# Reordering the output matmuls of the adapter feed-forward so that the base projection is issued before the wait for the adapter activations

A Trainium2 kernel in raw Bass, reviewed for correctness before it was run.

## The reference

~~~python
import numpy as np
import jax
import jax.numpy as jnp
def _softmax(x, axis=-1):
    return jax.nn.softmax(x, axis=axis)
def _gelu(x):
    return jax.nn.gelu(x, approximate=True)
def _silu(x):
    return jax.nn.silu(x)
def _sigmoid(x):
    return jax.nn.sigmoid(x)
def _layernorm(x, axis=-1, eps=1e-05):
    m = jnp.mean(x, axis=axis, keepdims=True)
    v = jnp.var(x, axis=axis, keepdims=True)
    return (x - m) / jnp.sqrt(v + eps)
def _scatter_add(tgt, idx, src, axis=0):
    return tgt.at[idx].add(src)
def _segment_sum(src, seg, n):
    return jax.ops.segment_sum(src, seg, n)
kernel_name = 'mk_macaron_d2_jaxref_r8_441be5'
def setup_inputs(seed: int=0):
    np.random.seed(seed)
    _w = jnp.asarray
    def _L0_attn_setup():
        import jax, jax.numpy as jnp
        import numpy as np
        DIM = 128
        HEADS = 16
        THS = 0.5
        C = float(np.e) * float(np.sqrt(1.0 / DIM))
        def _pm_c(key, shape):
            return jnp.where(jax.random.bernoulli(key, 0.5, shape), C, -C).astype(jnp.float32)
        key = jax.random.key(seed)
        ks = jax.random.split(key, 7)
        b, n = (2, 256)
        return {'x': jax.random.normal(ks[0], (b, n, DIM), jnp.float32), 'qkv_weight': _pm_c(ks[1], (3 * DIM, DIM)), 'qkv_weight_mask': jax.random.normal(ks[2], (3 * DIM, DIM), jnp.float32), 'out_weight': _pm_c(ks[3], (DIM, DIM)), 'out_weight_mask': jax.random.normal(ks[4], (DIM, DIM), jnp.float32), 'out_bias': _pm_c(ks[5], (DIM,)), 'out_bias_mask': jax.random.normal(ks[6], (DIM,), jnp.float32)}
    _L0_attn_in = _L0_attn_setup()
    def _L0_ffn_setup():
        import jax, jax.numpy as jnp
        import numpy as np
        E = 8
        D = 128
        DO = 128
        R = 64
        H = 32
        B, T = (8, 256)
        key = jax.random.key(seed)
        ks = jax.random.split(key, 12)
        s = lambda k, shape, fan: jax.random.normal(k, shape, jnp.float32) / np.sqrt(fan)
        return {'x': jax.random.normal(ks[0], (B, T, D), jnp.float32), 'W_base': s(ks[1], (D, DO), D), 'b_base': jnp.zeros((DO,), jnp.float32), 'Wd1': s(ks[2], (E, D, H), D), 'bd1': jnp.zeros((E, H), jnp.float32), 'Wd2': s(ks[3], (E, H, D), H), 'bd2': jnp.zeros((E, D), jnp.float32), 'Wa_down': s(ks[4], (E, D, R), D), 'ba_down': jnp.zeros((E, R), jnp.float32), 'Wa_up': s(ks[5], (E, R, DO), R), 'ba_up': jnp.zeros((E, DO), jnp.float32)}
    _L0_ffn_in = _L0_ffn_setup()
    def _L1_attn_setup():
        import jax, jax.numpy as jnp
        import numpy as np
        from jax import lax
        B, L, D, N, DT_RANK = (2, 256, 128, 16, 64)
        def _scan_op(l, r):
            g_l, h_l = l
            g_r, h_r = r
            return (g_l * g_r, g_r * h_l + h_r)
        key = jax.random.key(seed)
        ks = jax.random.split(key, 8)
        x = jax.random.normal(ks[0], (B, L, D), dtype=jnp.float32)
        conv_kernel = jax.random.normal(ks[1], (3, 1, D), dtype=jnp.float32) * (1.0 / np.sqrt(3.0))
        A_log = jnp.log(jnp.repeat(jnp.arange(1, N + 1, dtype=jnp.float32)[None, :], D, axis=0))
        W_bc = jax.random.normal(ks[2], (D, 2 * N), dtype=jnp.float32) * (1.0 / np.sqrt(D))
        b_bc = jnp.zeros((2 * N,), dtype=jnp.float32)
        Dcoeff = jnp.ones((D,), dtype=jnp.float32)
        W_dt = jax.random.normal(ks[3], (D, DT_RANK), dtype=jnp.float32) * (1.0 / np.sqrt(D))
        b_dt = jnp.zeros((DT_RANK,), dtype=jnp.float32)
        W_dtp = jax.random.normal(ks[4], (DT_RANK, D), dtype=jnp.float32) * (1.0 / np.sqrt(DT_RANK))
        u01 = jax.random.uniform(ks[5], (D,), dtype=jnp.float32, minval=0.001, maxval=0.1)
        b_dtp = u01 + jnp.log(1.0 - jnp.exp(-u01))
        return {'x': x, 'conv_kernel': conv_kernel, 'A_log': A_log, 'W_bc': W_bc, 'b_bc': b_bc, 'Dcoeff': Dcoeff, 'W_dt': W_dt, 'b_dt': b_dt, 'W_dtp': W_dtp, 'b_dtp': b_dtp}
    _L1_attn_in = _L1_attn_setup()
    def _L1_ffn_setup():
        import jax, jax.numpy as jnp
        import numpy as np
        H = 128
        I = 4 * H
        E = 8
        K = 2
        B, S = (2, 128)
        STD = 0.02 / np.sqrt(H)
        key = jax.random.key(seed)
        ks = jax.random.split(key, 8)
        x = jax.random.normal(ks[0], (B, S, H), dtype=jnp.float32)
        gate_w = jax.random.normal(ks[1], (H, E), dtype=jnp.float32) * STD
        bias = jnp.zeros((E,), dtype=jnp.float32)
        up_w = jax.random.normal(ks[2], (E, H, I), dtype=jnp.float32) * STD
        up_b = jnp.zeros((E, I), dtype=jnp.float32)
        down_w = jax.random.normal(ks[3], (E, I, H), dtype=jnp.float32) * STD
        down_b = jnp.zeros((E, H), dtype=jnp.float32)
        sw_up = jax.random.normal(ks[4], (H, I), dtype=jnp.float32) * STD
        sb_up = jnp.zeros((I,), dtype=jnp.float32)
        sw_down = jax.random.normal(ks[5], (I, H), dtype=jnp.float32) * STD
        sb_down = jnp.zeros((H,), dtype=jnp.float32)
        return {'x': x, 'gate_w': gate_w, 'bias': bias, 'up_w': up_w, 'up_b': up_b, 'down_w': down_w, 'down_b': down_b, 'sw_up': sw_up, 'sb_up': sb_up, 'sw_down': sw_down, 'sb_down': sb_down}
    _L1_ffn_in = _L1_ffn_setup()
    _d = {'L0_attn_x': _L0_attn_in['x'], 'L0_attn_qkv_weight': _L0_attn_in['qkv_weight'], 'L0_attn_qkv_weight_mask': _L0_attn_in['qkv_weight_mask'], 'L0_attn_out_weight': _L0_attn_in['out_weight'], 'L0_attn_out_weight_mask': _L0_attn_in['out_weight_mask'], 'L0_attn_out_bias': _L0_attn_in['out_bias'], 'L0_attn_out_bias_mask': _L0_attn_in['out_bias_mask'], 'L0_ffn_W_base': _L0_ffn_in['W_base'], 'L0_ffn_b_base': _L0_ffn_in['b_base'], 'L0_ffn_Wd1': _L0_ffn_in['Wd1'], 'L0_ffn_bd1': _L0_ffn_in['bd1'], 'L0_ffn_Wd2': _L0_ffn_in['Wd2'], 'L0_ffn_bd2': _L0_ffn_in['bd2'], 'L0_ffn_Wa_down': _L0_ffn_in['Wa_down'], 'L0_ffn_ba_down': _L0_ffn_in['ba_down'], 'L0_ffn_Wa_up': _L0_ffn_in['Wa_up'], 'L0_ffn_ba_up': _L0_ffn_in['ba_up'], 'L1_attn_conv_kernel': _L1_attn_in['conv_kernel'], 'L1_attn_A_log': _L1_attn_in['A_log'], 'L1_attn_W_bc': _L1_attn_in['W_bc'], 'L1_attn_b_bc': _L1_attn_in['b_bc'], 'L1_attn_Dcoeff': _L1_attn_in['Dcoeff'], 'L1_attn_W_dt': _L1_attn_in['W_dt'], 'L1_attn_b_dt': _L1_attn_in['b_dt'], 'L1_attn_W_dtp': _L1_attn_in['W_dtp'], 'L1_attn_b_dtp': _L1_attn_in['b_dtp'], 'L1_ffn_gate_w': _L1_ffn_in['gate_w'], 'L1_ffn_bias': _L1_ffn_in['bias'], 'L1_ffn_up_w': _L1_ffn_in['up_w'], 'L1_ffn_up_b': _L1_ffn_in['up_b'], 'L1_ffn_down_w': _L1_ffn_in['down_w'], 'L1_ffn_down_b': _L1_ffn_in['down_b'], 'L1_ffn_sw_up': _L1_ffn_in['sw_up'], 'L1_ffn_sb_up': _L1_ffn_in['sb_up'], 'L1_ffn_sw_down': _L1_ffn_in['sw_down'], 'L1_ffn_sb_down': _L1_ffn_in['sb_down']}
    _x0 = _d['L0_attn_x']
    _d['L0_attn_x'] = jax.random.normal(jax.random.fold_in(jax.random.key(seed), 1), (8, 512, 128), dtype=_x0.dtype)
    del _x0
    return _d
def reference(L0_attn_x, L0_attn_qkv_weight, L0_attn_qkv_weight_mask, L0_attn_out_weight, L0_attn_out_weight_mask, L0_attn_out_bias, L0_attn_out_bias_mask, L0_ffn_W_base, L0_ffn_b_base, L0_ffn_Wd1, L0_ffn_bd1, L0_ffn_Wd2, L0_ffn_bd2, L0_ffn_Wa_down, L0_ffn_ba_down, L0_ffn_Wa_up, L0_ffn_ba_up, L1_attn_conv_kernel, L1_attn_A_log, L1_attn_W_bc, L1_attn_b_bc, L1_attn_Dcoeff, L1_attn_W_dt, L1_attn_b_dt, L1_attn_W_dtp, L1_attn_b_dtp, L1_ffn_gate_w, L1_ffn_bias, L1_ffn_up_w, L1_ffn_up_b, L1_ffn_down_w, L1_ffn_down_b, L1_ffn_sw_up, L1_ffn_sb_up, L1_ffn_sw_down, L1_ffn_sb_down):
    def _L0_attn_ref(x, qkv_weight, qkv_weight_mask, out_weight, out_weight_mask, out_bias, out_bias_mask):
        import jax, jax.numpy as jnp
        import numpy as np
        DIM = 128
        HEADS = 16
        THS = 0.5
        C = float(np.e) * float(np.sqrt(1.0 / DIM))
        def _pm_c(key, shape):
            return jnp.where(jax.random.bernoulli(key, 0.5, shape), C, -C).astype(jnp.float32)
        b, n, _ = x.shape
        h, d = (HEADS, DIM // HEADS)
        dt = x.dtype
        g_qkv = (jax.nn.sigmoid(qkv_weight_mask) > THS).astype(dt)
        qkv = jnp.einsum('bnk,ok->bno', x, g_qkv * qkv_weight)
        qkv = qkv.reshape(b, n, 3, h, d)
        q, k, v = (jnp.transpose(qkv[:, :, i], (0, 2, 1, 3)) for i in range(3))
        scale = DIM ** (-0.5)
        dots = jnp.einsum('bhid,bhjd->bhij', q, k) * scale
        attn = jax.nn.softmax(dots, axis=-1)
        out = jnp.einsum('bhij,bhjd->bhid', attn, v)
        out = jnp.transpose(out, (0, 2, 1, 3)).reshape(b, n, h * d)
        g_w = (jax.nn.sigmoid(out_weight_mask) > THS).astype(dt)
        g_b = (jax.nn.sigmoid(out_bias_mask) > THS).astype(dt)
        out = jnp.einsum('bnk,ok->bno', out, g_w * out_weight) + g_b * out_bias
        return out
    def _L0_ffn_ref(x, W_base, b_base, Wd1, bd1, Wd2, bd2, Wa_down, ba_down, Wa_up, ba_up):
        import jax, jax.numpy as jnp
        import numpy as np
        E = 8
        D = 128
        DO = 128
        R = 64
        H = 32
        B, T = (8, 256)
        base = jnp.einsum('btd,do->bto', x, W_base) + b_base
        h = jax.nn.relu(jnp.einsum('btd,edh->ebth', x, Wd1) + bd1[:, None, None, :])
        recon = jnp.einsum('ebth,ehd->ebtd', h, Wd2) + bd2[:, None, None, :]
        losses = jnp.mean((recon - x[None]) ** 2, axis=(2, 3))
        idx = jnp.argmin(losses, axis=0)
        a = jax.nn.relu(jnp.einsum('btd,bdr->btr', x, Wa_down[idx]) + ba_down[idx][:, None, :])
        adapter_out = jnp.einsum('btr,bro->bto', a, Wa_up[idx]) + ba_up[idx][:, None, :]
        return base + adapter_out
    def _L1_attn_ref(x, conv_kernel, A_log, W_bc, b_bc, Dcoeff, W_dt, b_dt, W_dtp, b_dtp):
        import jax, jax.numpy as jnp
        import numpy as np
        from jax import lax
        B, L, D, N, DT_RANK = (2, 256, 128, 16, 64)
        def _scan_op(l, r):
            g_l, h_l = l
            g_r, h_r = r
            return (g_l * g_r, g_r * h_l + h_r)
        u = lax.conv_general_dilated(x, conv_kernel, window_strides=(1,), padding='SAME', dimension_numbers=('NWC', 'WIO', 'NWC'), feature_group_count=D)
        u = jax.nn.silu(u)
        Acoeff = -jnp.exp(A_log)
        BC = u @ W_bc + b_bc
        Bcoeff, Ccoeff = jnp.split(BC, 2, axis=-1)
        dt = (u @ W_dt + b_dt) @ W_dtp + b_dtp
        dt = jnp.log1p(jnp.exp(dt))
        alpha = jnp.exp(jnp.einsum('dn,bld->bldn', Acoeff, dt))
        beta = jnp.einsum('bln,bld,bld->bldn', Bcoeff, x, dt)
        _, hs = lax.associative_scan(_scan_op, (alpha, beta), axis=1)
        y = jnp.einsum('bln,bldn->bld', Ccoeff, hs)
        y = y + x * Dcoeff[None, None, :]
        return y
    def _L1_ffn_ref(x, gate_w, bias, up_w, up_b, down_w, down_b, sw_up, sb_up, sw_down, sb_down):
        import jax, jax.numpy as jnp
        import numpy as np
        H = 128
        I = 4 * H
        E = 8
        K = 2
        B, S = (2, 128)
        STD = 0.02 / np.sqrt(H)
        b, s, h = x.shape
        xf = x.reshape(-1, h)
        T = xf.shape[0]
        scores = jax.nn.sigmoid(xf @ gate_w + bias)
        top_scores, top_idx = jax.lax.top_k(scores, K)
        top_scores = top_scores / (jnp.sum(top_scores, axis=-1, keepdims=True) + 1e-06)
        w = jnp.zeros((T, E), dtype=xf.dtype).at[jnp.arange(T)[:, None], top_idx].add(top_scores)
        up = jnp.einsum('th,ehi->tei', xf, up_w) + up_b
        hact = jax.nn.gelu(up, approximate=False)
        eo = jnp.einsum('tei,eih->teh', hact, down_w) + down_b
        combined = jnp.einsum('teh,te->th', eo * 0.1, w)
        shared = (jax.nn.gelu(xf @ sw_up + sb_up, approximate=False) @ sw_down + sb_down) * 0.1
        out = (shared + combined).reshape(b, s, h)
        out = out / (jnp.max(jnp.abs(out), axis=-1, keepdims=True) + 1e-06)
        return out
    x = L0_attn_x
    x = x + 0.5 * _L0_ffn_ref(_layernorm(x, axis=-1), L0_ffn_W_base, L0_ffn_b_base, L0_ffn_Wd1, L0_ffn_bd1, L0_ffn_Wd2, L0_ffn_bd2, L0_ffn_Wa_down, L0_ffn_ba_down, L0_ffn_Wa_up, L0_ffn_ba_up)
    x = x + _L0_attn_ref(_layernorm(x, axis=-1), L0_attn_qkv_weight, L0_attn_qkv_weight_mask, L0_attn_out_weight, L0_attn_out_weight_mask, L0_attn_out_bias, L0_attn_out_bias_mask)
    x = x + 0.5 * _L0_ffn_ref(_layernorm(x, axis=-1), L0_ffn_W_base, L0_ffn_b_base, L0_ffn_Wd1, L0_ffn_bd1, L0_ffn_Wd2, L0_ffn_bd2, L0_ffn_Wa_down, L0_ffn_ba_down, L0_ffn_Wa_up, L0_ffn_ba_up)
    x = x + 0.5 * _L1_ffn_ref(_layernorm(x, axis=-1), L1_ffn_gate_w, L1_ffn_bias, L1_ffn_up_w, L1_ffn_up_b, L1_ffn_down_w, L1_ffn_down_b, L1_ffn_sw_up, L1_ffn_sb_up, L1_ffn_sw_down, L1_ffn_sb_down)
    x = x + _L1_attn_ref(_layernorm(x, axis=-1), L1_attn_conv_kernel, L1_attn_A_log, L1_attn_W_bc, L1_attn_b_bc, L1_attn_Dcoeff, L1_attn_W_dt, L1_attn_b_dt, L1_attn_W_dtp, L1_attn_b_dtp)
    x = x + 0.5 * _L1_ffn_ref(_layernorm(x, axis=-1), L1_ffn_gate_w, L1_ffn_bias, L1_ffn_up_w, L1_ffn_up_b, L1_ffn_down_w, L1_ffn_down_b, L1_ffn_sw_up, L1_ffn_sb_up, L1_ffn_sw_down, L1_ffn_sb_down)
    return x
_drawn_inputs = setup_inputs
def setup_inputs(seed=0):
    import zlib
    import numpy as np
    out = dict(_drawn_inputs(seed))
    spreads = {'L0_ffn_b_base': (0.0, 0.1),
     'L0_ffn_bd1': (0.0, 0.1),
     'L0_ffn_bd2': (0.0, 0.1),
     'L0_ffn_ba_down': (0.0, 0.1),
     'L0_ffn_ba_up': (0.0, 0.1),
     'L1_attn_b_bc': (0.0, 0.322),
     'L1_attn_Dcoeff': (1.0, 0.2),
     'L1_attn_b_dt': (0.0, 0.8),
     'L1_ffn_bias': (0.0, 0.1),
     'L1_ffn_up_b': (0.0, 0.8),
     'L1_ffn_down_b': (0.0, 0.1),
     'L1_ffn_sb_up': (0.0, 0.8),
     'L1_ffn_sb_down': (0.0, 0.1)}
    factors = {'L1_ffn_up_w': 25.652, 'L1_ffn_down_w': 8.0, 'L1_ffn_sw_up': 8.0, 'L1_ffn_sw_down': 8.0}
    for name, (base, spread) in spreads.items():
        noise = np.random.default_rng([zlib.crc32(name.encode()), seed]).standard_normal(out[name].shape)
        drawn = base * np.exp(spread * noise) if base else spread * noise
        out[name] = jnp.asarray(drawn.astype(out[name].dtype))
    for name, factor in factors.items():
        out[name] = (out[name] * factor).astype(out[name].dtype)
    return out
~~~

## The kernel before

This version passed the check below.

Parts that the change does not touch are left out, as marked.

~~~python
from collections import namedtuple
from contextlib import ExitStack
import concourse.bass as bass
from concourse import mybir
ALU = mybir.AluOpType
ACT = mybir.ActivationFunctionType
AX = mybir.AxisListType
F32 = mybir.dt.float32
BF16 = mybir.dt.bfloat16
P = 128
NB, L, D = 8, 512, 128
NC = L // P
EPS = 1e-5
def record(**named):
    return namedtuple("Record", named)(**named)
def over_sequences(eng, step):
    step(0, None, 0)
    with eng.Fori(0, NB // 2 - 1) as i:
        step(2 * i + 1, 2 * i, 1)
        step(2 * i + 2, 2 * i + 1, 0)
    step(NB - 1, NB - 2, 1)
    step(None, NB - 1, 0)
# ... lines 23 to 105 left out
def normalise(dve, g, b, out, rstd_ready):
# ... lines 107 to 110 left out
    return last
E0, H0, R0 = 8, 32, 64
HALF = E0 // 2
WSEL = R0 + D + 1
BIAS_ROWS = 96
LOSSCOL = P + D + 1
S_AT = 384
XT_RING = 3
def adapter_weights(block, ctx, nc, g, w, ins, sem):
# ... lines 120 to 127 left out
    w2 = ctx.enter_context(nc.sbuf_tensor("aw_w2", [P, 2, D], F32))
    w2T = ctx.enter_context(nc.sbuf_tensor("aw_w2T", [P, 2, P], F32))
    block_mask = ctx.enter_context(nc.sbuf_tensor("aw_block", [P, HALF, H0], F32))
    base_row = ctx.enter_context(nc.sbuf_tensor("aw_base", [1, D], F32))
    base_at = ctx.enter_context(nc.sbuf_tensor("aw_base_at", [R0 + 1, D], F32))
    junk = ctx.enter_context(nc.sbuf_tensor("aw_junk", [P, E0], F32))
    bd1 = ctx.enter_context(nc.sbuf_tensor("aw_bd1", [BIAS_ROWS, E0 * H0], F32))
    bd1_rest = ctx.enter_context(nc.sbuf_tensor("aw_bd1_rest", [64, E0 * H0], F32))
    pT = ctx.enter_context(nc.psum_tensor("aw_pT", [P, 2, 512], F32))
    pW = ctx.enter_context(nc.psum_tensor("aw_pW", [P, 2, 512], F32))
    pB = ctx.enter_context(nc.psum_tensor("aw_pB", [P, 2, 512], F32))
    @block.sync
    def _(sp):
        sp.dma_start(w2[:, :, :], ins["L0_ffn_Wd2"].rearrange("(g e) h d -> (e h) g d", g=2)).then_inc(ld, 16)
        sp.dma_start(w.wd1[:, :, :], ins["L0_ffn_Wd1"].rearrange("e d h -> d e h")).then_inc(ld, 16)
        sp.dma_start(w.sel[:, :, 0:R0], ins["L0_ffn_Wa_down"].rearrange("e d r -> d e r")).then_inc(ld, 16)
        sp.dma_start(w.wbase[:, :], ins["L0_ffn_W_base"]).then_inc(ld, 16)
    @block.scalar
    def _(act):
        act.wait_ge(mk, 1)
        act.dma_start(w.sel[0:R0, :, R0:R0 + D], ins["L0_ffn_Wa_up"].rearrange("e r o -> r e o")).then_inc(ld2, 16)
        act.dma_start(w.sel[R0:R0 + 1, :, R0:R0 + D], ins["L0_ffn_ba_up"].rearrange("(a e) o -> a e o", a=1)
                      ).then_inc(ld2, 16)
        act.dma_start(w.sel[0:R0, :, R0 + D], ins["L0_ffn_ba_down"].rearrange("e r -> r e"),
                      allow_slow_non_contiguous=True).then_inc(ld2, 16)
        for k in range(3):
            act.dma_start(bd1[32 * k:32 * k + 1, :], ins["L0_ffn_bd1"].rearrange("(a e) h -> a (e h)", a=1)
                          ).then_inc(ld2, 16)
        act.dma_start(w.b2T[:, :], ins["L0_ffn_bd2"].rearrange("e d -> d e"),
                      allow_slow_non_contiguous=True).then_inc(ld2, 16)
        act.dma_start(base_at[R0:R0 + 1, :], ins["L0_ffn_b_base"].rearrange("(a o) -> a o", a=1)).then_inc(ld2, 16)
    @block.gpsimd
    def _(pool):
        pool.memset(bd1[:, :], 0.0)
        pool.memset(w.sel[:, :, R0:WSEL], 0.0).then_inc(mk, 1)
        pool.memset(w.ones3[:, :], 1.0)
        pool.memset(block_mask[:, :, :], 1.0)
        pool.memset(w.expert_mask[:, :, :], 0.0).then_inc(mk, 1)
        pool.wait_ge(mk, 2)
        pool.affine_select(out=block_mask[:, :, :], in_=block_mask[:, :, :], compare_op=ALU.is_ge, fill=0.0,
                           base=0, pattern=[[-H0, HALF], [0, H0]], channel_multiplier=1).then_inc(mk, 1)
        pool.wait_ge(mk, 3)
        pool.affine_select(out=block_mask[:, :, :], in_=block_mask[:, :, :], compare_op=ALU.is_ge, fill=0.0,
                           base=H0 - 1, pattern=[[H0, HALF], [0, H0]], channel_multiplier=-1).then_inc(mk, 1)
        pool.wait_ge(mk, 4)
        for half in range(2):
            last = pool.tensor_copy(w.expert_mask[:, half, half * HALF:(half + 1) * HALF], block_mask[:, :, 0])
        last.then_inc(mk, 1)
        pool.iota(w.down_count[:, :], pattern=[[1, E0]], base=-E0, channel_multiplier=0,
                  allow_small_or_imprecise_dtypes=True).then_inc(mk, 1)
    @block.tensor
    def _(pe):
        pe.wait_ge(g.consts_made, 3)
        pe.wait_ge(ld, 64)
        for half in range(2):
            last = pe.transpose(pT[:, half, 0:P], w2[:, half, :], g.identf[:, :])
        last.then_inc(tr, 1)
        pe.wait_ge(cp, 1)
        pe.wait_ge(ld2, 128)
        for half in range(2):
            pe.matmul(pW[:, half, 0:P], w2T[:, half, :], w2T[:, half, :], start=True, stop=True)
            last = pe.matmul(pB[:, half, 0:E0], w2T[:, half, :], w.b2T[:, :], start=True, stop=True)
        last.then_inc(mm, 1)
    @block.vector
    def _(dve):
        dve.wait_ge(ld, 64)
        dve.wait_ge(ld2, 128)
        dve.wait_ge(mk, 6)
        dve.tensor_copy(w.bd1_parts[:, :], bd1[:, :]).then_inc(bp, 1)
        dve.wait_ge(bp, 1)
        dve.tensor_tensor(bd1_rest[:, :], bd1[0:64, :], w.bd1_parts[0:64, :], ALU.subtract).then_inc(bp, 1)
        dve.wait_ge(bp, 2)
        dve.tensor_copy(w.bd1_parts[0:64, :], bd1_rest[:, :]).then_inc(bp, 1)
        dve.wait_ge(bp, 3)
        dve.tensor_tensor(w.bd1_parts[0:32, :], bd1_rest[0:32, :], w.bd1_parts[0:32, :], ALU.subtract)
        dve.tensor_tensor(w.sel[R0:R0 + 1, :, R0:R0 + D], w.sel[R0:R0 + 1, :, R0:R0 + D],
                          base_at[R0:R0 + 1, :].rearrange("p (a o) -> p a o", a=1).broadcast_to([1, E0, D]), ALU.add)
        dve.wait_ge(tr, 1)
        dve.tensor_copy(w2T[:, :, :], pT[:, :, 0:P]).then_inc(cp, 1)
        for half in range(2):
            x_cols = slice(P, P + D) if half == 0 else slice(0, D)
            dve.tensor_scalar(w.loss[:, half, x_cols], w2[:, half, :], -2.0, None, ALU.mult)
        dve.tensor_scalar(w.b2_slope[:, :], w.b2T[:, :], -2.0, None, ALU.mult)
        dve.scalar_tensor_tensor(out=w.b2_const[:, :], in0=w.b2T[:, :], scalar=float(L), in1=w.b2T[:, :],
                                 op0=ALU.mult, op1=ALU.mult)
        dve.wait_ge(mm, 1)
        for half in range(2):
            h_cols = slice(0, P) if half == 0 else slice(D + 1, LOSSCOL)
            one = P + D if half == 0 else D
            dve.tensor_tensor(w.loss[:, half, h_cols], pW[:, half, 0:P],
                              block_mask[:, :, :].rearrange("p e h -> p (e h)"), ALU.mult)
            dve.tensor_tensor_reduce(junk[:, :], pB[:, half, 0:E0], w.expert_mask[:, half, :], 2.0, 0.0,
                                     ALU.mult, ALU.add, w.loss[:, half, one:one + 1]).then_inc(st, 1)
            dve.wait_ge(st, half + 1)
def adapter_ffn(nc, g, w, sem, tag, rows=None, lead=None, ins=None, ahead=None, experts=None, places=None):
    s = record(**{n: sem(f"{tag}_{n}") for n in (
        "var", "rstd", "ones", "xn_ready", "xT_done", "xT_ready", "h_done", "h_ready", "gram_done", "score_ready",
        "loss_done",
        "adapter_ready", "a_done", "a_ready", "y_done", "y_free", "pick", "score")})
    with ExitStack() as ctx:
        def sb(name, shape):
            return ctx.enter_context(nc.sbuf_tensor(f"{tag}_{name}", shape, F32))
        def ps(name, shape):
            return ctx.enter_context(nc.psum_tensor(f"{tag}_{name}", shape, F32))
        hx = [sb(f"hx{i}", [P, NC, 2 * P + D + 1]) for i in range(2)]
        xT = [sb(f"xT{i}", [P, L]) for i in range(XT_RING)]
        x_sum = [sb(f"x_sum{i}", [P, 1]) for i in range(2)]
        picked = [sb(f"picked{i}", [P, WSEL]) for i in range(2)]
        aT = [sb(f"aT{i}", [R0 + 1, L]) for i in range(2)]
        junk = sb("junk", [P, 2, LOSSCOL])
        part = sb("part", [P, 2])
        score = sb("score", [P, E0])
        small = sb("small", [P, 4, E0])
        pT = ps("pT", [P, NC, P])
        pH = [ps(f"pH{i}", [P, 2, 2 * P]) for i in range(2)]
        pG = [ps(f"pG{i}", [P, 512]) for i in range(2)]
        pS = pG[1][:, S_AT:S_AT + E0]
        pR = ps("pR", [P, NC, P])
        pR_flat = pR[:, :, :].rearrange("p c t -> p (c t)")
        pA = ps("pA", [P, 512])
        pY = ps("pY", [P, NC, D])
        x_cols = slice(P, P + D)
        one_col = slice(P + D, P + D + 1)
        gram_cols = [slice(0, LOSSCOL), slice(P, P + LOSSCOL)]
        h_cols = [slice(0, P), slice(P + D + 1, 2 * P + D + 1)]
        block = ctx.enter_context(nc.Block())
        def over_steps(step):
            for b in range(NB):
                step(b, b - 1 if b else None, b % 2)
            step(None, NB - 1, 0)
        behind = rows if rows is not None else lead
        def has_next(b, ahead):
            return b is not None and (not isinstance(b, int) or b + ahead < NB)
        @block.sync
        def _(sp):
            if rows is not None:
                load_shared(sp, rows, ins)
                load_scan_weights(sp, ahead, ins)
                load_biases(sp, experts, ins)
            if lead is not None:
                fill_sorted(sp, places)
                sp.wait_ge(lead.s.ones, 1)
                write_stacks(sp, lead, 0)
                for group in range(GROUPS):
                    load_stacks(sp, lead, 0, group)
        @block.gpsimd
        def _(pool):
            def ones():
                for i in range(2):
                    pool.memset(hx[i][:, :, one_col], 1.0)
                    last = pool.memset(aT[i][:, :], 1.0)
                last.then_inc(s.ones, 1)
            take_rstd(pool, g, s.var, s.rstd, ones)
            if lead is not None:
                make_empty_row(pool, places)
            if rows is not None:
                make_moe_constants(pool, experts)
                for b in range(NB):
                    take_scale(pool, g, rows.t, b)
            if lead is not None:
                attention_lead_pool(pool, g, lead)
        @block.tensor
        def _(pe):
            pe.wait_ge(s.ones, 1)
            def transpose(b, par):
                pe.wait_ge(s.xn_ready, b + 1)
                for c in range(NC):
                    last = pe.transpose(pT[:, c, :], hx[par][:, c, x_cols], g.identf[:, :])
                last.then_inc(s.xT_done, 1)
            def transpose_rows(b):
                r = rows.s
                pe.wait_ge(r.xn_ready, b + 1)
                if b > 0:
                    pe.wait_ge(r.logit_taken, b)
                for c in range(NC):
                    last = pe.transpose(pR[:, c, :], experts.rows[:, b * NC + c, 0:D], g.identf[:, :])
                last.then_inc(r.xT_done, 1)
            def row_logits(b):
                r = rows.s
                pe.wait_ge(r.w_in, 32)
                pe.wait_ge(r.xT_ready, b + 1)
                for c in range(NC):
                    last = pe.matmul(pR_flat[:, c * E1:(c + 1) * E1], rows.xT_all[:, b, c * P:(c + 1) * P], rows.gate[:, :],
                                     start=True, stop=True)
                last.then_inc(r.logit_done, 1)
            def step(new, old, par):
                if new is not None:
                    pe.wait_ge(s.xT_ready, new + 1)
                    for c in range(NC):
                        pe.matmul(pH[c // 2][:, c % 2, :], w.ones3[:, :], w.bd1_parts[:, :], start=True, stop=False)
                        last = pe.matmul(pH[c // 2][:, c % 2, :], xT[new % XT_RING][:, c * P:(c + 1) * P],
                                         w.wd1[:, :, :].rearrange("d e h -> d (e h)"), start=False, stop=True)
                        if c % 2:
                            last.then_inc(s.h_done, 1)
                    if has_next(new, 1):
                        transpose(new + 1, 1 - par)
                    if rows is not None and new > 2:
                        transpose_rows(new - 3)
                    if lead is not None and new > 2:
                        attention_lead_pe(pe, g, w, lead, pR, new - 3)
                    pe.wait_ge(s.h_ready, 2 * new + 2)
                    if new > 0:
                        pe.wait_ge(s.pick, (3 + E0 - 1) * (new - 1) + 1)
                    for half in range(2):
                        for c in range(NC):
                            last = pe.matmul(pG[half][:, 0:LOSSCOL], hx[par][:, c, h_cols[half]],
                                      hx[par][:, c, gram_cols[half]], start=(c == 0), stop=(c == NC - 1))
                    last.then_inc(s.gram_done, 1)
                if old is not None:
                    pe.wait_ge(s.adapter_ready, old + 1)
                    pe.matmul(pA[0:R0, :], picked[1 - par][:, 0:R0], xT[old % XT_RING][:, :],
                              start=True, stop=True).then_inc(s.a_done, 1)
                if new is not None:
                    if rows is not None and new > 2:
                        row_logits(new - 3)
                if old is not None:
                    pe.wait_ge(s.a_ready, old + 1)
                    pe.wait_ge(s.y_free, old + 1)
                    for c in range(NC):
                        pe.matmul(pY[:, c, :], xT[old % XT_RING][:, c * P:(c + 1) * P], w.wbase[:, :],
                                  start=True, stop=False)
                        last = pe.matmul(pY[:, c, :], aT[1 - par][:, c * P:(c + 1) * P],
                                         picked[1 - par][0:R0 + 1, R0:R0 + D], start=False, stop=True)
                    last.then_inc(s.y_done, 1)
                if new is not None:
                    pe.wait_ge(s.score_ready, new + 1)
                    pe.matmul(pS, g.onesf[:, :], score[:, :], start=True, stop=True
                              ).then_inc(s.loss_done, 1)
            transpose(0, 0)
            over_steps(step)
            if rows is not None:
                for b in range(NB - 3, NB):
                    transpose_rows(b)
                    row_logits(b)
        @block.scalar
        def _(act):
            def copy_transposed(b, par):
                act.wait_ge(s.xT_done, b + 1)
                if b > 1:
                    act.wait_ge(s.score_ready, b - 1)
                act.activation(xT[b % XT_RING][:, :], pT[:, :, :].rearrange("p c t -> p (c t)"), ACT.Identity,
                               accum_out=x_sum[par][:, :]).then_inc(s.xT_ready, 1)
            def step(new, old, par):
                if new is not None:
                    for q in range(2):
                        act.wait_ge(s.h_done, 2 * new + q + 1)
                        for half in range(2):
                            last = act.activation(hx[par][:, 2 * q:2 * q + 2, h_cols[half]],
                                                  pH[q][:, :, half * P:(half + 1) * P], ACT.Relu)
                        last.then_inc(s.h_ready, 1)
                    if rows is not None and new > 2:
                        store_rows(new - 3)
                    if lead is not None and new > 2:
                        attention_lead_act(act, lead, pR, new - 3)
                if old is not None:
                    act.wait_ge(s.a_done, old + 1)
                    act.activation(aT[1 - par][0:R0, :], pA[0:R0, :], ACT.Relu,
                                   bias=picked[1 - par][0:R0, R0 + D:WSEL]).then_inc(s.a_ready, 1)
                if has_next(new, 1):
                    if new > 1:
                        act.wait_ge(s.y_done, new - 1)
                    copy_transposed(new + 1, 1 - par)
                if rows is not None and new is not None and new > 2:
                    take_logits(new - 3)
                if rows is not None and (new is None or new > 1):
                    norm_rows(NB - 2 if new is None else new - 2)
                if lead is not None and new == 2:
                    scale_rows(act, g, lead.t, 0, lead.xn).then_inc(lead.s.xn_ready, 1)
            def norm_rows(b):
                scale_rows(act, g, rows.t, b, experts.rows[:, b * NC:(b + 1) * NC, :]).then_inc(rows.s.xn_ready, 1)
            def store_rows(b):
                act.wait_ge(rows.s.xT_done, b + 1)
                act.copy(rows.xT_all[:, b, :], pR_flat).then_inc(rows.s.xT_ready, 1)
            def take_logits(b):
                act.wait_ge(rows.s.logit_done, b + 1)
                act.copy(rows.logit[:, b * NC:(b + 1) * NC, :].rearrange("p c e -> p (c e)"), pR_flat[:, 0:NC * E1]
                         ).then_inc(rows.s.logit_taken, 1)
            copy_transposed(0, 0)
            over_steps(step)
            if rows is not None:
                for b in range(NB - 3, NB):
                    if b == NB - 1:
                        norm_rows(b)
                    store_rows(b)
                    take_logits(b)
        @block.vector
        def _(dve):
            score_chain = Chain(dve, s.score, 3)
            pick_chain = Chain(dve, s.pick, 3 + E0 - 1)
            def norm(b, par):
                normalise(dve, g, b, hx[par][:, :, x_cols], s.rstd).then_inc(s.xn_ready, 1)
            def step(new, old, par):
                if new is not None:
                    dve.wait_ge(s.gram_done, new + 1)
                    score_chain.begin(new)
                    for half in range(2):
                        dve.tensor_tensor_reduce(junk[:, half, :], pG[half][:, 0:LOSSCOL], w.loss[:, half, :], 1.0,
                                                 0.0, ALU.mult, ALU.add, part[:, half:half + 1])
                    score_chain.link(dve.scalar_tensor_tensor(out=score[:, :], in0=w.b2_slope[:, :],
                                                              scalar=x_sum[par][:, 0:1], in1=w.b2_const[:, :],
                                                              op0=ALU.mult, op1=ALU.add))
                    score_chain.link(dve.scalar_tensor_tensor(out=score[:, :], in0=w.expert_mask[:, 0, :],
                                                              scalar=part[:, 0:1], in1=score[:, :],
                                                              op0=ALU.mult, op1=ALU.add))
                    dve.scalar_tensor_tensor(out=score[:, :], in0=w.expert_mask[:, 1, :], scalar=part[:, 1:2],
                                             in1=score[:, :], op0=ALU.mult, op1=ALU.add).then_inc(s.score_ready, 1)
                    if has_next(new, 2):
                        norm(new + 2, par)
                    dve.wait_ge(s.loss_done, new + 1)
                    pick_chain.begin(new)
                    loss = pS
                    score_chain.link(dve.tensor_reduce(small[:, 0, 0:1], loss, AX.X, ALU.min))
                    score_chain.end()
                    pick_chain.link(dve.scalar_tensor_tensor(out=small[:, 1, :], in0=loss, scalar=small[:, 0, 0:1],
                                                             in1=w.down_count[:, :], op0=ALU.is_equal, op1=ALU.mult))
                    pick_chain.link(dve.tensor_reduce(small[:, 0, 1:2], small[:, 1, :], AX.X, ALU.min))
                    pick_chain.link(dve.tensor_scalar(small[:, 2, :], w.down_count[:, :], small[:, 0, 1:2], None,
                                                      ALU.is_equal))
                    out = picked[par][:, :]
                    for e in range(E0):
                        if e == 0:
                            ins = dve.tensor_scalar(out, w.sel[:, e, :], small[:, 2, e:e + 1], None, ALU.mult)
                        else:
                            ins = dve.scalar_tensor_tensor(out=out, in0=w.sel[:, e, :], scalar=small[:, 2, e:e + 1],
                                                           in1=out, op0=ALU.mult, op1=ALU.add)
                        if e < E0 - 1:
                            pick_chain.link(ins)
                    pick_chain.end()
                    ins.then_inc(s.adapter_ready, 1)
                if old is not None:
                    dve.wait_ge(s.y_done, old + 1)
                    x = g.X[:, old]
                    dve.scalar_tensor_tensor(out=x, in0=pY[:, :, :], scalar=0.5, in1=x, op0=ALU.mult, op1=ALU.add
                                             ).then_inc(s.y_free, 1)
                    last = take_stats(dve, g, old, s.y_free, old + 2)
                    if behind is not None:
                        last.then_inc(behind.t.stats, 1)
            dve.sem_inc(s.y_free, 1)
            take_variance(dve, g, s.var)
            dve.wait_ge(s.ones, 1)
            norm(0, 0)
            norm(1, 1)
            over_steps(step)
NH, DH = 16, D // 16
GROUPS, GH = 4, 4
PAIRS = NH // 2
SCALE = float(D) ** -0.5
Q_PARTS = (0, 0, 0, 1, 1, 2)
K_PARTS = (0, 1, 2, 0, 1, 0)
STACK = len(Q_PARTS) * DH
LOAD_COUNT = 16 * 4
VW = 32
def attention_weights(block, ctx, nc, g, w, ins, sem):
    ld = sem("tw_loaded")
    mk = sem("tw_masked")
    tr = sem("tw_transposed")
    cp = sem("tw_copied")
    def sb(name, shape):
        return ctx.enter_context(nc.sbuf_tensor(name, shape, F32))
    wt, mask, masked = sb("tw_w", [P, 4, D]), sb("tw_m", [P, 4, D]), sb("tw_masked_w", [P, 4, D])
    bias, bias_mask = sb("tw_b", [P, D]), sb("tw_bm", [P, D])
    pT = ctx.enter_context(nc.psum_tensor("tw_pT", [P, 4, P], F32))
    @block.sync
    def _(sp):
        for dst, qkv, out in ((wt, "L0_attn_qkv_weight", "L0_attn_out_weight"),
                              (mask, "L0_attn_qkv_weight_mask", "L0_attn_out_weight_mask")):
            sp.dma_start(dst[:, 0:3, :], ins[qkv].rearrange("(j o) k -> o j k", o=P)).then_inc(ld, 16)
            sp.dma_start(dst[:, 3, :], ins[out]).then_inc(ld, 16)
        sp.dma_start(bias[:, :], ins["L0_attn_out_bias"].rearrange("(a o) -> a o", a=1).broadcast_to([P, D])
                     ).then_inc(ld, 16)
        sp.dma_start(bias_mask[:, :], ins["L0_attn_out_bias_mask"].rearrange("(a o) -> a o", a=1).broadcast_to([P, D])
                     ).then_inc(ld, 16)
    @block.vector
    def _(dve):
        dve.wait_ge(ld, 96)
        dve.scalar_tensor_tensor(out=masked[:, :, :], in0=mask[:, :, :], scalar=0.0, in1=wt[:, :, :],
                                 op0=ALU.is_gt, op1=ALU.mult).then_inc(mk, 1)
        dve.scalar_tensor_tensor(out=w.bo[:, :], in0=bias_mask[:, :], scalar=0.0, in1=bias[:, :],
                                 op0=ALU.is_gt, op1=ALU.mult)
        dve.wait_ge(tr, 1)
        dve.tensor_copy(w.wT[:, :, :], pT[:, :, :]).then_inc(cp, 1)
    @block.tensor
    def _(pe):
        pe.wait_ge(mk, 1)
        for j in range(4):
            last = pe.transpose(pT[:, j, :], masked[:, j, :], g.identf[:, :])
        last.then_inc(tr, 1)
ORDER = (1, 3, 0, 2)
MS_ROWS = 3 * GH * NC
Z_PLAN = [("max1", "seq", 1, "end"), ("out3", "prev", 2, "end"), ("v", "next", 3, "mid"), ("oT", "prev", 4, "mid"),
          ("max2", "seq", 5, "end"), ("y", "prev", 6, "mid"), ("out0", "seq", 6, "end"), ("max3", "seq", 9, "end"),
          ("out1", "seq", 10, "end"), ("xT", "after", 11, "mid"), ("q", "after", 12, "mid"), ("max0", "next", 13, "end"),
          ("k", "after", 14, "mid"), ("out2", "seq", 14, "end")]
Z_HEAD = [("xT", 0), ("q", 0), ("k", 0), ("v", 0), ("max0", 0), ("xT", 1), ("q", 1), ("k", 1)]
RING_BANKS = 3
def follows(nxt):
    return nxt is not None and not (isinstance(nxt, int) and nxt == NB - 1)
def ring_plan(prev, seq, nxt):
    after = nxt + 1 if follows(nxt) else None
    who = {"prev": prev, "seq": seq, "next": nxt, "after": after}
    missing = {name: sum(whose == name for _, whose, _, _ in Z_PLAN) for name in who}
    if seq is None:
        number = len(Z_HEAD) + NB * len(Z_PLAN) - missing["prev"] - missing["next"] - 2 * missing["after"]
# ... lines 531 to 549 left out
HEAD_AHEAD = 4
def attention_inputs(nc, ctx, sem):
    def sb(name, shape, dt=F32):
        return ctx.enter_context(nc.sbuf_tensor(f"at_{name}", shape, dt))
# ... lines 554 to 559 left out
    q_dram = nc.dram_tensor("q_stack", (NH, DH, len(Q_PARTS), L), BF16, kind="Internal").ap()
    k_dram = nc.dram_tensor("k_stack", (NH, DH, len(K_PARTS), L), BF16, kind="Internal").ap()
# ... lines 562 to 667 left out
def attention(nc, g, w, a, sem, places):
# ... lines 669 to 671 left out
    M_COUNT = 16 * GH
    with ExitStack() as ctx:
        def sb(name, shape, dt=F32):
            return ctx.enter_context(nc.sbuf_tensor(f"at_{name}", shape, dt))
        def ps(name, shape):
            return ctx.enter_context(nc.psum_tensor(f"at_{name}", shape, F32))
# ... lines 678 to 779 left out
        def _(pe):
# ... lines 781 to 850 left out
            def values(seq, slot):
# ... lines 852 to 857 left out
                for h4 in range(GH):
                    last = pe.matmul(po[VW * h4:VW * (h4 + 1), :], va[:, tile, group * GH + h4, :],
                                     probs[:, (slot % 2) * GH + h4, :], start=(tile == 0), stop=(tile == 3),
                                     skip_group_check=True)
                last.then_inc(s.pv_done, 1)
            def iteration(prev, seq, nxt):
# ... lines 864 to 1011 left out
NI = I1 // P
NT = NB * NC
RANK_AT = (0, 2)
LOADS = 16 * 4
BIG = 3.0e38
COMBINE = 0.1
SPLIT = (5, 3)
FIRST_SEQ = (0, SPLIT[0], NB)
FIRST_TILE = tuple(NC * b for b in FIRST_SEQ)
HT = tuple(NC * n for n in SPLIT)
HB = tuple((2 * n * P + E1 * (P - 1)) // P for n in HT)
FIRST_BLOCK = (0, HB[0], sum(HB))
TB = sum(HB)
ROW = D + 5
PAIR, OTHER, GATE = slice(D, D + 2), slice(D + 2, D + 4), slice(D + 4, D + 5)
PAIR_ROWS = 2 * NB * L
X_BUFS, Y_BUFS, T_BUFS, U_BUFS = 8, 12, 3, 6
ROUTE_STEPS, RANK_STEP, LIST_STEPS = 34, 12, 4
AHEAD = 6
FINISH_AT, PIECES = 6, 5
Y_LOAD_AT = {9: (0, 1), 16: (2,), 21: (3,), 26: (4,)}
SHIFT_AT = {11: 0, 16: 1}
def dispatch_rows(nc, sb, sem):
    return record(
        empty=sb("empty_row", [P, ROW]), filled=sem("rows_filled"), made=sem("empty_made"),
        sorted=[nc.dram_tensor(f"sorted_rows{i}", (TB * P, ROW), F32, kind="Internal").ap() for i in range(2)],
        pairs=[nc.dram_tensor(f"pair_rows{i}", (PAIR_ROWS, D), F32, kind="Internal").ap() for i in range(2)])
# ... lines 1039 to 1056 left out
MADE = 13
# ... lines 1058 to 1063 left out
BIAS_LOADS = 16 * (1 + E1)
EXPERT_LOADS = 16 * E1
# ... lines 1066 to 1085 left out
def moe_tiles(nc, ctx, sem, tag):
    def sb(name, shape):
        return ctx.enter_context(nc.sbuf_tensor(f"{tag}_{name}", shape, F32))
# ... lines 1089 to 1112 left out
def moe_ffn(nc, g, v, m, ins, dram, sem, tag, spare, ahead=None, lead=None, out=None):
# ... lines 1114 to 1121 left out
    with ExitStack() as ctx:
        def sb(name, shape, dt=F32):
            return ctx.enter_context(nc.sbuf_tensor(f"{tag}_{name}", shape, dt))
        def ps(name, shape):
            return ctx.enter_context(nc.psum_tensor(f"{tag}_{name}", shape, F32))
# ... lines 1127 to 1220 left out
        def _(pool):
# ... lines 1222 to 1225 left out
            def scatter(n):
                tile, k = n // 2, n % 2
                pool.indirect_dma_start(sorted_rows, bass.IndirectOffsetOnAxis(ap=index[:, k, tile:tile + 1], axis=0),
                                        v.rows[:, tile, :], None, bounds_check=TB * P - 1, oob_is_err=False
                                        ).then_inc(scattered[n // (2 * HT[0])], 16)
            def put(j):
                pool.wait_ge(s.y_ready, j + 1)
                pool.indirect_dma_start(pair_rows, bass.IndirectOffsetOnAxis(ap=y_id[j % Y_BUFS][:, :], axis=0),
                                        y[j % Y_BUFS][:, :], None, bounds_check=PAIR_ROWS - 1, oob_is_err=False
                                        ).then_inc(y_out[j % Y_BUFS], 16)
            pool.wait_ge(s.placed, 1)
# ... lines 1237 to 1441 left out
        def _(pe):
# ... lines 1443 to 1508 left out
            def sum_up(b):
# ... lines 1510 to 1515 left out
                pe.matmul(sums, g.identf[:, :], acc[:, b * NC:(b + 1) * NC, :].rearrange("p c d -> p (c d)"),
                          start=True, stop=False)
                for k in range(2):
                    last = pe.matmul(sums, g.identf[:, :], yb[b % 2][:, k, :, :].rearrange("p c d -> p (c d)"),
                                     start=False, stop=(k == 1))
                last.then_inc(s.summed, 1)
            if lead is not None:
# ... lines 1523 to 1528 left out
NS = 16
RT = 64
DG = P // NS
ROUNDS = 4
TILES = 4
A_RING = 2
X_RING = 3
DT_RING = 6
B_RING = 4
HC_RING = 8
LOW = 64
X_SEQS = 3
PARTS = 3
# ... lines 1542 to 1550 left out
SCAN_LOADS = 9
# ... lines 1552 to 1596 left out
def scan_inputs(nc, ctx, sem, tag):
    def sb(name, shape, dt=F32):
        return ctx.enter_context(nc.sbuf_tensor(f"{tag}_{name}", shape, dt))
    return record(
# ... lines 1601 to 1607 left out
        dt_dram=nc.dram_tensor(f"{tag}_dt_rows", (2, D, L), F32, kind="Internal").ap(),
# ... lines 1609 to 1614 left out
def scan_banks(nc, ctx, tiles, tag):
    zx, zy = (ctx.enter_context(nc.psum_tensor(f"{tag}_{n}", [P, L], F32)) for n in ("zx", "zy"))
# ... lines 1617 to 1797 left out
def selective_scan(nc, g, q, lead, m2, v, ins, sem, tag):
# ... lines 1799 to 1801 left out
    with ExitStack() as ctx:
        def sb(name, shape, dt=F32):
            return ctx.enter_context(nc.sbuf_tensor(f"{tag}_{name}", shape, dt))
        def ps(name, shape):
            return ctx.enter_context(nc.psum_tensor(f"{tag}_{name}", shape, F32))
# ... lines 1807 to 1898 left out
        def _(pe):
# ... lines 1900 to 1912 left out
            def skip_term(b):
                if b > 0:
                    pe.wait_ge(y.y_taken, b)
                for t in range(TILES):
                    rows = slice(32 * t, 32 * t + 32)
                    pe.matmul(pY[rows, :], q.diag_d[:, rows], s.xT[b % X_SEQS][:, 1:L + 1], start=True, stop=False,
                              skip_group_check=True)
            def add_group(b, n):
                wait_for(pe, y.hc, NS * b + n)
                tile = n % TILES
                first = (ROUNDS - 1 - n // TILES) * DG
                pe.matmul(pY[32 * tile:32 * tile + 32, :], q.total[:, first:first + 32], hc[(NS * b + n) % HC_RING][:, :],
                          start=False, stop=(n // TILES == ROUNDS - 1), skip_group_check=True).then_inc(s.summed, 1)
            def transpose_rows(b):
                pe.wait_ge(r.xn_ready, b + 1)
# ... lines 1928 to 2072 left out
def macaron(nc, ins, out):
    with ExitStack() as ctx:
        def sb(name, shape, dt=F32):
            return ctx.enter_context(nc.sbuf_tensor(name, shape, dt))
        taken = []
        def sem(name):
            taken.append(nc.alloc_semaphore(name=name))
            return taken[-1]
        taken_once = []
        def sem_once(name):
            taken_once.append(nc.alloc_semaphore(name=name))
            return taken_once[-1]
        g = record(
            X=sb("X", [P, NB, NC, D]), mean=sb("mean", [P, NB, NC]), rstd=sb("rstd", [P, NB, NC]),
# ... lines 2087 to 2125 left out
_INS = ['L0_attn_x', 'L0_attn_qkv_weight', 'L0_attn_qkv_weight_mask', 'L0_attn_out_weight', 'L0_attn_out_weight_mask',
# ... lines 2127 to 2131 left out
_OUTS = [((NB, L, D), 'float32')]
def kernel(**inputs):
# ... lines 2134 to 2136 left out
    from concourse.bass_utils import run_bass_kernel_spmd as _run
    nc = _bacc.Bacc("TRN2", target_bir_lowering=False, num_devices=1)
    arrays, ins = {}, {}
    for name in _INS:
        a = _np.ascontiguousarray(inputs[name])
        arrays[f"in_{name}_dram"] = a
        ins[name] = nc.dram_tensor(f"in_{name}_dram", a.shape, _mybir.dt.from_np(a.dtype), kind="ExternalInput").ap()
    shape, dtype = _OUTS[0]
    out = nc.dram_tensor("out_0_dram", shape, _mybir.dt.from_np(_np.dtype(dtype)), kind="ExternalOutput").ap()
# ... lines 2146 to 2149 left out
~~~

## The change

The output of the adapter feed-forward is the sum of a base projection (`xT` times `w.wbase`) and an adapter projection (`aT` times the picked up-weights). Only the second needs the ScalarE ReLU result. The change issues the four base matmuls as soon as `pY` is free, then waits on `s.a_ready` and accumulates the four adapter matmuls on top. TensorE thus has work to do while ScalarE produces `aT`.

~~~diff
--- before.py
+++ after.py
@@ -340,15 +340,16 @@
                 if new is not None:
                     if rows is not None and new > 2:
                         row_logits(new - 3)
                 if old is not None:
-                    pe.wait_ge(s.a_ready, old + 1)
                     pe.wait_ge(s.y_free, old + 1)
                     for c in range(NC):
                         pe.matmul(pY[:, c, :], xT[old % XT_RING][:, c * P:(c + 1) * P], w.wbase[:, :],
-                                  start=True, stop=False)
+                                  start=True, stop=False, skip_group_check=True)
+                    pe.wait_ge(s.a_ready, old + 1)
+                    for c in range(NC):
                         last = pe.matmul(pY[:, c, :], aT[1 - par][:, c * P:(c + 1) * P],
-                                         picked[1 - par][0:R0 + 1, R0:R0 + D], start=False, stop=True)
+                                         picked[1 - par][0:R0 + 1, R0:R0 + D], start=False, stop=True, skip_group_check=True)
                     last.then_inc(s.y_done, 1)
                 if new is not None:
                     pe.wait_ge(s.score_ready, new + 1)
                     pe.matmul(pS, g.onesf[:, :], score[:, :], start=True, stop=True
~~~

## The check

The check is the build for the chip, then a run in the instruction-level simulator with its race detector on. The run must end, and the outputs must be finite and agree with the reference within bounds. The ways it can end:

A. it passes
B. a data race: two accesses to the same memory (SBUF, PSUM or DRAM) that nothing orders, a PSUM bank conflict among them
C. a semaphore race: a wait that different increments can meet, or an increment or clear that is not ordered with a wait and can change what the wait sees
D. deadlock or hang: instructions wait on each other for ever, whether the build finds the cycle, the simulator stops, or the run times out
E. NaN or inf turns up in an output or on the way
F. wrong values: finite, but they differ from the reference by more than the check allows
G. a read of memory that was never written or still holds another tile's data, or an access out of bounds
H. the build refuses the kernel: no space, an operand or instruction that the hardware rules do not allow, or a check of the builder such as low-precision accumulation
I. the chip stops the program with an error

## The review, before the run

**PSUM written-bits of `pY` (least trusted).** `pY = ps("pY", [P, NC, D])` holds 4 × 128 fp32 = 512 values per partition, exactly one 2 KiB bank. All four column tiles `pY[:, c, :]` share that bank and all four partition quadrants.

Before the change the order was start c0, add c0, start c1, add c1, and so on. Each start cleared the bits of finished tiles only, which did no harm.

Now four starts come first, then four adds. The Trainium skill, "PSUM — Partial Sum Buffer", says that a start matmul clears the written-bits of the whole bank on the quadrants it writes and leaves the data alone. A later matmul without start overwrites where the bit is clear. Traced:

- start c0: bits set on columns 0–127.
- start c1: the bank is cleared, bits set on 128–255 only.
- start c2: the bank is cleared, bits set on 256–383 only.
- start c3: the bank is cleared, bits set on 384–511 only.
- `start=False` for c0, c1, c2: bits clear, so the adapter product overwrites the base product.
- `start=False` for c3: bits set, so it adds as intended.

Tiles 0, 1 and 2 therefore lose `xn @ W_base`, in all 8 sequences and in every call of `adapter_ffn`. `skip_group_check=True` on both matmuls silences the check on open groups but changes no bits. Other uses of the flag keep their groups in separate quadrants: `po[VW * h4:VW * (h4 + 1), :]` with `VW = 32`, and `pY[rows, :]` in `skip_term`. Here the groups differ in columns only.

**Size of the error.** `W_base` is drawn at 1/sqrt(128) and x is layer-normalised, so the base term has spread near 1. It is added with 0.5, so three quarters of the tokens are off by about 0.5 per element on a residual of about unit size. Later routing also sees wrong rows. The base bias survives because it is folded into `w.sel` row `R0`. No bound meant to verify this kernel would admit such an error. All values remain finite.

**Order of `pY`.** PE writes it after `pe.wait_ge(s.y_free, old + 1)`, which still precedes the first write. `dve.sem_inc(s.y_free, 1)` gives 1 at the start and each DVE read adds 1, so the wait covers the read of `old - 1`. DVE reads after `s.y_done`, still on the last matmul. Safe.

**`xT[old % XT_RING]`.** It is read slightly earlier. It was already read by the `pA` matmul, and its fill was awaited through `s.xT_ready`. ACT refills a slot after `act.wait_ge(s.y_done, new - 1)`, and `y_done` still follows every read. Safe.

**`aT` and `picked`.** Only the second loop reads `aT`, and `pe.wait_ge(s.a_ready, old + 1)` stands before it. `picked` is covered by `s.adapter_ready`. Safe.

**Semaphore counts.** No increment was added or removed, and `y_done` still rises once per sequence. The first step (`old` None), the loop trips and the last step (`new` None) issue the same waits as before.

**Deadlock.** `a_ready` depends on `a_done`, which PE issues earlier. `y_free` depends on the previous sequence's DVE work. Swapping the two waits makes no cycle.

**Bank conflicts.** `pT`, two `pH`, two `pG`, `pR`, `pA` and `pY` take eight banks. ACT reads `pA` while PE writes `pY`, which are different banks. Safe.

**Build.** Shapes, dtypes and the keyword are ones the kernel already uses.

**Uninitialised reads.** All 512 columns are written before DVE reads them.

Chances: A 3%, B 1%, C 0.5%, D 0.5%, E 0.5%, F 92%, G 0.5%, H 1.5%, I 0.5%.

Forecast: F

## The result

The version gave wrong values.

~~~text
output 0 (8, 512, 128): relative error 4.949e-01 (under 2e-2 is asked for); farthest at (6, 103, 6): -20.8253231048584 for -7.04858922958374
~~~

## The repair

A later version passed the same check. Against the failing version:

~~~diff
--- before.py
+++ after.py
@@ -338,19 +338,19 @@
                     pe.matmul(pA[0:R0, :], picked[1 - par][:, 0:R0], xT[old % XT_RING][:, :],
                               start=True, stop=True).then_inc(s.a_done, 1)
                 if new is not None:
                     if rows is not None and new > 2:
                         row_logits(new - 3)
                 if old is not None:
                     pe.wait_ge(s.y_free, old + 1)
                     for c in range(NC):
                         pe.matmul(pY[:, c, :], xT[old % XT_RING][:, c * P:(c + 1) * P], w.wbase[:, :],
-                                  start=True, stop=False, skip_group_check=True)
+                                  start=(c == 0), stop=False, skip_group_check=True)
                     pe.wait_ge(s.a_ready, old + 1)
                     for c in range(NC):
                         last = pe.matmul(pY[:, c, :], aT[1 - par][:, c * P:(c + 1) * P],
                                          picked[1 - par][0:R0 + 1, R0:R0 + D], start=False, stop=True, skip_group_check=True)
                     last.then_inc(s.y_done, 1)
                 if new is not None:
                     pe.wait_ge(s.score_ready, new + 1)
                     pe.matmul(pS, g.onesf[:, :], score[:, :], start=True, stop=True
                               ).then_inc(s.loss_done, 1)
~~~

## Why

**The lines.** `pY = ps("pY", [P, NC, D])` holds 4 × 128 = 512 fp32 values per partition, which is one whole 2 KiB PSUM bank. The failing version first runs four matmuls with `start=True, stop=False, skip_group_check=True`, one per column tile `pY[:, c, :]`. Then it runs four adapter matmuls with `start=False`.

**The rule.** The Trainium skill, "PSUM — Partial Sum Buffer", states that a starting matmul clears the written-bits of the entire bank on the quadrants it writes, and leaves the data. A matmul without start adds where the bit is set and overwrites where it is clear.

**Order of events for one sequence:**

1. Start on c = 0 sets the bits of columns 0–127.
2. Start on c = 1 clears the bank and sets 128–255.
3. Start on c = 2 clears the bank and sets 256–383.
4. Start on c = 3 clears the bank and sets 384–511.
5. The adapter matmuls for c = 0, 1 and 2 meet clear bits and overwrite. The base product is lost.
6. The adapter matmul for c = 3 meets set bits and adds.

So three of four row tiles reach `scalar_tensor_tensor(out=x, in0=pY[:, :, :], scalar=0.5, ...)` without `xT` times `w.wbase`. This holds for all 8 sequences in each call. The base bias is kept, because it was added into row `R0` of `w.sel`.

In the version before the change each tile's start was followed at once by its own add. A later start then cleared only the bits of tiles already finished, and their data stayed.

**From there to the message.** The lost term has spread near 1 and enters with factor 0.5, in the first call on rows of about unit size. The later layers work on the damaged rows. Everything stays finite, and the tool reports "relative error 4.949e-01 (under 2e-2 is asked for)".

**The repair.** The only changed line is `start=(c == 0), stop=False, skip_group_check=True`. The start on c = 0 clears the whole bank on all four quadrants. The base matmuls for c = 1, 2 and 3 then find clear bits, overwrite the previous sequence's data and set their bits. After the four, all 512 columns are marked, and every adapter matmul adds. This cures the arithmetic; the version with it passed.

**What the repair leaves in place.** The moved `pe.wait_ge(s.a_ready, old + 1)`, the split into two loops and both `skip_group_check=True` flags stand unchanged in the repaired version. The split made the old start flags wrong, and passes with the new ones. The skip flag does not touch the bits. Whether the check would have refused the four open groups without it was not run. The order of `pY`, `xT` and `aT` among engines is also unchanged by the repair.

**Not settled.** The worst element is off by about 13.8 (-20.83 for -7.05), far more than the direct loss of about 0.5. Some later stage probably enlarged it; which one was not measured. The mapping of token 103 to a column tile is in lines left out, so that position does not say whether its own tile lost the base term. Attention and the scan mix tokens within a sequence in any case.

## On a chip

Yes: the chip would also overwrite the base product in three of four column tiles and give wrong numbers without any error. This rests on the Trainium skill, "PSUM — Partial Sum Buffer", which reports as measured on trn2 that a second start in the same bank and quadrant clears the first group's bits and that nothing guards against it. The kernel was not run on a chip here.

## The review in hindsight

The forecast was right, in letter and in cause. The deciding step was to compute that `pY` fills exactly one bank and then trace the written-bits through all eight matmuls in the new order. That gave "`start=False` for c0, c1, c2: bits clear, so the adapter product overwrites the base product." The repair changes just the start flag of the base matmuls for c = 1, 2 and 3.

Comparing the other printed uses of `skip_group_check=True` also helped. Those keep their groups in separate quadrants, while here the groups differ in columns only, so the flag's presence elsewhere was no evidence of safety.

One thing was left thin. The size estimate, "off by about 0.5 per element on a residual of about unit size", describes only the direct loss. The observed worst difference is about 13.8. The review mentioned wrong routing later, but not how far the error could grow. This did not affect the verdict, since the estimated direct loss alone was already enough to expect a failure.

## What to carry to other kernels

When a change turns "start, add" per tile into "all starts, then all adds", check whether the tiles share a PSUM bank and partition quadrants. If they do, a start issued while another group there is still open clears that group's bits, and its next add overwrites. The repair here puts start only on the first matmul issued in the shared bank and quadrants. With that idiom, check that this start covers every quadrant the other tiles write and that the tiles' columns are disjoint, since their first matmuls must find clear bits to overwrite. Disjoint columns do not protect open groups from one another's starts, and a flag that skips the group check does not change what the bits do.
